# A change to a kernel

A Trainium2 kernel in Tile for eight cores. Each change is traced through the code before it is run; then its result is given, and at the end why.

## The inputs

From the reference program:

~~~python
kernel_name = 'mk_flamingo_gated_d1_seqx_r2_df3764'
~~~

The reference program's inputs, by name, type and shape, before any split over the cores:

~~~text
x: bfloat16 [16, 256, 512]
ctx_1024: bfloat16 [16, 256, 512]
g_xattn: bfloat16 [1]
g_ffn: bfloat16 [1]
L0_xattn_Wq: bfloat16 [512, 512]
L0_xattn_Wkv: bfloat16 [512, 1024]
L0_ffn_gate_w: bfloat16 [512, 8]
L0_ffn_gate_b: bfloat16 [8]
L0_ffn_w1: bfloat16 [8, 512, 512]
L0_ffn_b1: bfloat16 [8, 512]
L0_ffn_w2: bfloat16 [8, 512, 512]
L0_ffn_b2: bfloat16 [8, 512]
L0_ffn_w3: bfloat16 [8, 512, 512]
L0_ffn_b3: bfloat16 [8, 512]
~~~

## The kernel

This version passes the check below.

~~~python
from contextlib import ExitStack
from concourse import mybir
import concourse.bass as bass
from concourse.masks import make_identity
F32 = mybir.dt.float32
I32 = mybir.dt.int32
BF = mybir.dt.bfloat16
FH = mybir.dt.float16
AF = mybir.ActivationFunctionType
OP = mybir.AluOpType
AX = mybir.AxisListType
ET = mybir.EngineType
E = 8
SL = 56
BLK = 5 * SL
NCOL = 288
NG = 2
DC = 16 * SL
ALL = [list(range(8))]
def input_shard_spec():
    r = ("core_a", "core_b", "hbm")
    return {"x": (r, None, None), "ctx_1024": (r, None, None)}
def kernel(tc, ins, outs):
    nc = tc.nc
    out = outs[0][:].flatten_outer_dims()
    x = ins["x"][:].flatten_outer_dims()
    ctx = ins["ctx_1024"][:].flatten_outer_dims()
    scale = 512 ** -0.5
    with ExitStack() as st:
        cst = st.enter_context(tc.tile_pool(name="cst", bufs=1))
        sm = st.enter_context(tc.tile_pool(name="sm", bufs=4))
        ps = st.enter_context(tc.tile_pool(name="ps", bufs=1, space=bass.MemoryType.PSUM))
        def T(shape, dt, name):
            return cst.tile(shape, dt, name=name)
        def pmm(name="mm"):
            return ps.tile([128, 512], F32, tag="mm", name=name, bufs=5)
        def ptp(shape, dt):
            return ps.tile(shape, dt, tag="tp", name="tp", bufs=3)
        xs = T([128, 4, 512], BF, "xs")
        cs = T([128, 4, 512], BF, "cs")
        wq = T([128, 4, 512], BF, "wq")
        wkv = T([128, 4, 1024], BF, "wkv")
        gw = T([128, 4, 8], BF, "gw")
        g2 = T([128, 2], BF, "g2")
        brow = T([12, 128], BF, "brow")
        wkvd = ins["L0_xattn_Wkv"][:].rearrange("(c p) d -> p c d", p=128)
        def rows(t, b):
            return t[256 * b : 256 * b + 256, :].rearrange("(c p) d -> p c d", p=128)
        nc.sync.dma_start(out=cs[:, 0:2, :], in_=rows(ctx, 0))
        nc.scalar.dma_start(out=xs[:, 0:2, :], in_=rows(x, 0))
        nc.sync.dma_start(out=wkv[:, :, 0:512], in_=wkvd[:, :, 0:512])
        nc.scalar.dma_start(out=wq[:], in_=ins["L0_xattn_Wq"][:].rearrange("(c p) d -> p c d", p=128))
        nc.sync.dma_start(out=wkv[:, :, 512:1024], in_=wkvd[:, :, 512:1024])
        nc.sync.dma_start(out=xs[:, 2:4, :], in_=rows(x, 1))
        nc.sync.dma_start(out=cs[:, 2:4, :], in_=rows(ctx, 1))
        for i, n in enumerate(("g_xattn", "g_ffn")):
            nc.sync.dma_start(out=g2[:, i : i + 1], in_=ins[n][:].unsqueeze(0).to_broadcast([128, 1]))
        nc.sync.dma_start(out=gw[:], in_=ins["L0_ffn_gate_w"][:].rearrange("(c p) e -> p c e", p=128))
        pid = nc.sync.partition_id()
        for i, n in enumerate(("L0_ffn_b1", "L0_ffn_b2", "L0_ffn_b3")):
            nc.sync.dma_start(out=brow[4 * i : 4 * i + 4, :], in_=ins[n][:][bass.ds(pid, 1), :].rearrange("e (c p) -> (e c) p", p=128))
        W = {}
        for l in (1, 2, 3):
            W[l] = T([128, 4, 512], BF, f"w{l}")
            nc.sync.dma_start(out=W[l][:], in_=ins[f"L0_ffn_w{l}"][:][bass.ds(pid, 1), :, :].rearrange("e (c p) d -> p (e c) d", p=128))
        idf = T([128, 128], F32, "idf")
        idb = T([128, 128], BF, "idb")
        idh = T([128, 128], FH, "idh")
        make_identity(nc, idf[:])
        nc.vector.tensor_copy(out=idb[:], in_=idf[:])
        nc.vector.tensor_copy(out=idh[:], in_=idf[:])
        mhalf = T([128, 1], F32, "mhalf")
        nc.vector.memset(mhalf[:], -0.5)
        ones = T([128, 128], FH, "ones")
        half = T([128, 128], BF, "half")
        nc.vector.memset(ones[:], 1.0)
        nc.vector.memset(half[:], 0.5)
        upper = T([128, 128], BF, "upper")
        nc.gpsimd.affine_select(out=upper[:], in_=ones[:], pattern=[[1, 128]], compare_op=OP.is_gt, fill=0.0, base=0, channel_multiplier=-1)
        iota = T([128, SL], FH, "iota")
        nc.gpsimd.iota(iota[:], pattern=[[1, SL]], base=-1024, channel_multiplier=0, allow_small_or_imprecise_dtypes=True)
        tg = T([128, 2], F32, "tg")
        nc.scalar.activation(out=tg[:], in_=g2[:], func=AF.Tanh)
        dense, send, recv, every = [], [], [], []
        for b in range(2):
            dense.append(T([128, 5, DC], BF, f"dense{b}"))
            send.append(T([128, 8, 2, 5, SL], BF, f"send{b}"))
            recv.append(T([128, 8, 2, 5, SL], BF, f"recv{b}"))
            every.append(T([128, 8, 2, 512], BF, f"every{b}"))
            nc.gpsimd.memset(dense[b][:], 0.0)
        cnts = [T([128, 2, 8], I32, f"cnts{b}") for b in range(2)]
        rcnt = [T([128, 8, 2], I32, f"rcnt{b}") for b in range(2)]
        one16 = T([1, 16], F32, "one16")
        nc.vector.memset(one16[:], 1.0)
        indp = T([128, 4, 32], BF, "indp")
        nc.gpsimd.memset(indp[:], 0.0)
        indT = T([128, 128], BF, "indT")
        indall = T([128, 8, 128], BF, "indall")
        vacc = T([128, 4, 2 * NG], F32, "vacc")
        vown = T([128, 4], F32, "vown")
        vall = T([128, 8, 4], F32, "vall")
        vrep = T([128, 4, 4, 32], F32, "vrep")
        nc.gpsimd.memset(vrep[:], 0.0)
        bias = T([128, 3, 4], F32, "bias")
        nb3 = T([128, 4], F32, "nb3")
        h = T([128, 4, 512], FH, "h")
        hT = T([128, 4, 512], FH, "hT")
        cT = T([128, 4, 512], BF, "cT")
        qT = T([128, 4, 512], FH, "qT")
        kT = T([128, 4, 512], FH, "kT")
        v = T([128, 4, 512], FH, "v")
        P = T([128, 4, 256], FH, "P")
        PT = T([128, 2, 2, 256], FH, "PT")
        x1b = T([128, 4, 512], BF, "x1b")
        h2 = T([128, 4, 512], FH, "h2")
        h2T = T([128, 4, 512], FH, "h2T")
        ind = T([128, 4, 8], BF, "ind")
        cc = st.enter_context(tc.collective(
            replica_groups=ALL, sems=8, stream="all",
            shared_outs=[t[:] for t in (*recv, *every, *rcnt, indall, vall)]))
        def bcast(i, dst, src, **pat):
            inc = cc.remote_dma_broadcast_einops(dst, src, remote_sem=cc.sems[i], **pat)
            cc.wait_inc(cc.sems[i], inc, acquire=[dst])
        def layernorm(src, dst):
            st6 = sm.tile([128, 6], F32, tag="st6", name="st6")
            mv = sm.tile([128, 2], F32, tag="mv", name="mv")
            rs = sm.tile([128, 1], F32, tag="rs", name="rs")
            nc.vector.bn_stats(out=st6[:], in_=src)
            nc.vector.bn_aggr(out=mv[:], in_=st6[:])
            nc.vector.tensor_scalar(out=rs[:], in0=mv[:, 1:2], scalar1=1e-5, scalar2=None, op0=OP.add)
            nc.gpsimd.tensor_tensor(out=rs[:], in0=rs[:], in1=mhalf[:], op=OP.pow)
            nc.vector.tensor_scalar(out=dst, in0=src, scalar1=mv[:, 0:1], scalar2=rs[:], op0=OP.subtract, op1=OP.mult)
        def transpose4(src, dst, c, ident, dt, copy):
            pt = ptp([128, 4, 128], dt)
            for k in range(4):
                nc.tensor.transpose(pt[:, k, :], src[:, c, 128 * k : 128 * k + 128], ident[:])
            copy(out=dst[:, :, 128 * c : 128 * c + 128], in_=pt[:])
        def project(w, w0, src, dst, b, copy):
            for o2 in range(2):
                p = pmm()
                for j in range(2):
                    o = w0 + 128 * (2 * o2 + j)
                    for k in range(4):
                        nc.tensor.matmul(p[:, 256 * j : 256 * j + 256], lhsT=w[:, k, o : o + 128], rhs=src[:, k, 256 * b : 256 * b + 256], start=(k == 0), stop=(k == 3))
                copy(out=dst[:, 2 * o2 : 2 * o2 + 2, 256 * b : 256 * b + 256], in_=p[:].rearrange("p (j t) -> p j t", j=2))
        def attention(b):
            for c in (2 * b, 2 * b + 1):
                transpose4(cs, cT, c, idb, BF, nc.scalar.copy)
                layernorm(xs[:, c, :], h[:, c, :])
            project(wkv, 0, cT, kT, b, nc.scalar.copy)
            for c in (2 * b, 2 * b + 1):
                transpose4(h, hT, c, idh, FH, nc.vector.tensor_copy)
            project(wq, 0, hT, qT, b, nc.vector.tensor_copy)
            p = pmm("sc")
            nmx = sm.tile([128, 2], F32, tag="nmx", name="nmx")
            rsum = sm.tile([128, 2], F32, tag="rsum", name="rsum")
            for j in range(2):
                q = 2 * b + j
                for o in range(4):
                    nc.tensor.matmul(p[:, 256 * j : 256 * j + 256], lhsT=qT[:, o, 128 * q : 128 * q + 128], rhs=kT[:, o, 256 * b : 256 * b + 256], start=(o == 0), stop=(o == 3))
            nc.vector.reduce_max(out=nmx[:], in_=p[:].rearrange("p (j k) -> p j k", j=2), axis=AX.X)
            nc.vector.tensor_scalar_mul(out=nmx[:], in0=nmx[:], scalar1=-scale)
            for j in range(2):
                nc.scalar.activation(out=P[:, 2 * b + j, :], in_=p[:, 256 * j : 256 * j + 256], func=AF.Exp, bias=nmx[:, j : j + 1], scale=scale, accum_out=rsum[:, j : j + 1])
            for c in (2 * b, 2 * b + 1):
                pv = pmm("pv")
                for k in range(4):
                    nc.tensor.matmul(pv[:], lhsT=cT[:, k, 128 * c : 128 * c + 128], rhs=wkv[:, k, 512:1024], start=(k == 0), stop=(k == 3))
                nc.scalar.copy(out=v[:, c, :], in_=pv[:])
            nc.vector.reciprocal(out=rsum[:], in_=rsum[:])
            nc.vector.tensor_scalar_mul(out=rsum[:], in0=rsum[:], scalar1=tg[:, 0:1])
            pt = ptp([128, 2, 2, 128], FH)
            for k in range(2):
                for j in range(2):
                    nc.tensor.transpose(pt[:, k, j, :], P[:, 2 * b + j, 128 * k : 128 * k + 128], idh[:])
            nc.vector.tensor_copy(out=PT[:, b], in_=pt[:].rearrange("p k j q -> p k (j q)"))
            for j in range(2):
                q = 2 * b + j
                pa = pmm("pa")
                for k in range(2):
                    nc.tensor.matmul(pa[:], lhsT=PT[:, b, k, 128 * j : 128 * j + 128], rhs=v[:, 2 * b + k, :], start=(k == 0), stop=(k == 1))
                x1f = sm.tile([128, 512], F32, tag="x1f", name="x1f", bufs=2)
                nc.vector.scalar_tensor_tensor(out=x1f[:], in0=pa[:], scalar=rsum[:, j : j + 1], in1=xs[:, q, :], op0=OP.mult, op1=OP.add)
                nc.scalar.copy(out=x1b[:, q, :], in_=x1f[:])
                layernorm(x1f[:], h2[:, q, :])
        def gate(b):
            for c in (2 * b, 2 * b + 1):
                transpose4(h2, h2T, c, idh, FH, nc.scalar.copy)
            lg = pmm("lg")
            for k in range(4):
                nc.tensor.matmul(lg[0:8, 0:256], lhsT=gw[:, k, :], rhs=h2T[:, k, 256 * b : 256 * b + 256], start=(k == 0), stop=(k == 3))
            lmx = sm.tile([8, 1], F32, tag="lmx", name="lmx")
            ls = sm.tile([8, 1], F32, tag="ls", name="ls")
            pr = sm.tile([8, 256], F32, tag="pr", name="pr", bufs=2)
            nc.vector.reduce_max(out=lmx[:], in_=lg[0:8, 0:256], axis=AX.X)
            nc.vector.tensor_scalar_mul(out=lmx[:], in0=lmx[:], scalar1=-1.0)
            nc.scalar.activation(out=pr[:], in_=lg[0:8, 0:256], func=AF.Exp, bias=lmx[:], scale=1.0, accum_out=ls[:])
            nc.vector.reciprocal(out=ls[:], in_=ls[:])
            nc.vector.tensor_scalar_mul(out=pr[:], in0=pr[:], scalar1=ls[:])
            pp = ptp([128, 2, 8], F32)
            for j in range(2):
                nc.tensor.transpose(pp[:, j, :], pr[:, 128 * j : 128 * j + 128], idf[0:8, 0:8])
            prt = sm.tile([128, 2, 8], F32, tag="prt", name="prt")
            nc.vector.tensor_copy(out=prt[:], in_=pp[:])
            m8 = sm.tile([128, 2, 8], F32, tag="m8", name="m8")
            for j in range(2):
                nc.vector.max(out=m8[:, j, :], in_=prt[:, j, :])
            ib = ind[:, 2 * b : 2 * b + 2, :]
            nc.vector.tensor_tensor(out=ib, in0=prt[:], in1=m8[:, :, 1:2].to_broadcast([128, 2, 8]), op=OP.is_ge)
            wtok = sm.tile([128, 2, 8], FH, tag="wtok", name="wtok")
            nc.vector.tensor_tensor(out=wtok[:], in0=prt[:], in1=ib, op=OP.mult)
            nc.gpsimd.tensor_copy(out=indp[:, 2 * b : 2 * b + 2, 0:8], in_=ib)
            pc = ptp([128, 2, 2, 8], F32)
            nc.tensor.matmul(pc[:, 0], lhsT=upper[:], rhs=ib, start=True, stop=True)
            nc.tensor.matmul(pc[:, 1], lhsT=half[:], rhs=ib, start=True, stop=True)
            nc.vector.tensor_scalar(out=cnts[b][:], in0=pc[:, 1], scalar1=SL / 2, scalar2=0.25, op0=OP.min, op1=OP.add)
            pos = sm.tile([128, 2, 8], FH, tag="pos", name="pos")
            nc.vector.scalar_tensor_tensor(out=pos[:], in0=ib, scalar=-1024.0, in1=pc[:, 0], op0=OP.mult, op1=OP.add)
            bcast(b, rcnt[b][:], cnts[b][:], rearrange="R p c S -> S p R c")
            for j in range(2):
                c = 2 * b + j
                S = sm.tile([128, 8, SL], FH, tag="S", name="S", bufs=2)
                WS = sm.tile([128, 8, SL], FH, tag="WS", name="WS", bufs=2)
                nc.vector.tensor_tensor(out=S[:], in0=iota[:].unsqueeze(1).to_broadcast([128, 8, SL]), in1=pos[:, j, :].unsqueeze(2).to_broadcast([128, 8, SL]), op=OP.is_equal)
                nc.gpsimd.tensor_tensor(out=WS[:], in0=S[:], in1=wtok[:, j, :].unsqueeze(2).to_broadcast([128, 8, SL]), op=OP.mult)
                for k in range(5):
                    p = pmm("sel")
                    if k < 4:
                        nc.tensor.matmul(p[:, 0 : 8 * SL], lhsT=h2[:, c, 128 * k : 128 * k + 128], rhs=S[:], start=True, stop=True)
                    else:
                        nc.tensor.matmul(p[:, 0 : 8 * SL], lhsT=ones[:], rhs=WS[:], start=True, stop=True)
                    (nc.scalar.copy if k % 2 else nc.vector.tensor_copy)(out=send[b][:, :, j, k, :], in_=p[:, 0 : 8 * SL].rearrange("p (e s) -> p e s", e=8))
            fl = lambda t: t[:].rearrange("p r c k s -> p r (c k s)")
            bcast(2 + b, fl(recv[b]), fl(send[b]), rearrange="R p S f -> S p R f")
        def compact(b):
            inc = sm.tile([1, 16], F32, tag="inc", name="inc")
            off = sm.tile([1, 16], I32, tag="off", name="off")
            rc = rcnt[b][0:1].rearrange("p r c -> p (r c)")
            nc.vector.tensor_tensor_scan(out=inc[:], data0=one16[:], data1=rc, initial=0.0, op0=OP.mult, op1=OP.add)
            nc.vector.tensor_tensor(out=inc[:], in0=inc[:], in1=rc, op=OP.subtract)
            nc.vector.tensor_scalar_mul(out=off[:], in0=inc[:], scalar1=2.0)
            _, offs = nc.values_load_multi_w_load_instructions(off[:], engines=[ET.DVE], min_val=0, max_val=DC - SL, skip_runtime_bounds_check_because="a sum of at most 15 counts, each clipped to SL")
            for i in range(16):
                nc.vector.tensor_copy(out=dense[b][:, :, bass.ds(offs[i], SL)], in_=recv[b][:, i // 2, i % 2])
        def experts(b):
            d = dense[b]
            h1 = [sm.tile([128, 4, NG * NCOL], BF, tag=f"h{l}", name=f"h{l}", bufs=2) for l in range(2)]
            wsum = sm.tile([128, 1], F32, tag="wsum", name="wsum")
            for l in range(2):
                src = (d, h1[0])[l]
                for g in range(NG):
                    for o in range(4):
                        p = pmm("ff")
                        for k in range(4):
                            nc.tensor.matmul(p[:, 0:NCOL], lhsT=W[l + 1][:, k, 128 * o : 128 * o + 128], rhs=src[:, k, NCOL * g : NCOL * g + NCOL], start=(k == 0), stop=(k == 3))
                        nc.scalar.activation(out=h1[l][:, o, NCOL * g : NCOL * g + NCOL], in_=p[:, 0:NCOL], func=AF.Relu, bias=bias[:, l, o : o + 1], scale=1.0)
            for g in range(NG):
                for o in range(4):
                    p = pmm("ff")
                    for k in range(4):
                        nc.tensor.matmul(p[:, 0:NCOL], lhsT=W[3][:, k, 128 * o : 128 * o + 128], rhs=h1[1][:, k, NCOL * g : NCOL * g + NCOL], start=(k == 0), stop=(k == 3))
                    junk = sm.tile([128, NCOL], BF, tag="junk", name="junk")
                    nc.vector.scalar_tensor_tensor(out=junk[:], in0=p[:, 0:NCOL], scalar=nb3[:, o : o + 1], in1=d[:, 4, NCOL * g : NCOL * g + NCOL], op0=OP.max, op1=OP.mult, accum_out=vacc[:, o, NG * b + g : NG * b + g + 1])
            nc.vector.reduce_sum(out=wsum[:], in_=d[:, 4, 0 : NG * NCOL], axis=AX.X)
            return wsum
        attention(0)
        bT = ptp([128, 12], BF)
        nc.tensor.transpose(bT[:], brow[:], idb[0:12, 0:12])
        nc.scalar.copy(out=bias[:].rearrange("p l c -> p (l c)"), in_=bT[:])
        nc.scalar.mul(out=nb3[:], in_=bT[:, 8:12], mul=-1.0)
        gate(0)
        attention(1)
        compact(0)
        gate(1)
        pit = ptp([128, 128], BF)
        nc.tensor.transpose(pit[:], indp[:].rearrange("p c e -> p (c e)"), idb[:])
        nc.scalar.copy(out=indT[:], in_=pit[:])
        bcast(4, indall[:], indT[:], repeat="R p f -> S p R f")
        for b in range(2):
            bcast(5 + b, every[b][:].rearrange("p r c d -> p r (c d)"), x1b[:, 2 * b : 2 * b + 2, :].rearrange("p c d -> p (c d)"), repeat="R p f -> S p R f")
        ws0 = experts(0)
        compact(1)
        ws1 = experts(1)
        wst = sm.tile([128, 1], F32, tag="wst", name="wst")
        nc.vector.tensor_add(out=wst[:], in0=ws0[:], in1=ws1[:])
        nc.vector.reduce_sum(out=vown[:], in_=vacc[:], axis=AX.X)
        nc.vector.scalar_tensor_tensor(out=vown[:], in0=bias[:, 2, :], scalar=wst[:], in1=vown[:], op0=OP.mult, op1=OP.add)
        bcast(7, vall[:], vown[:], repeat="R p f -> S p R f")
        nc.vector.tensor_copy(out=vrep[:, :, :, 0:8], in_=vall[:].rearrange("p e o -> p o e").unsqueeze(2).to_broadcast([128, 4, 4, 8]))
        vp = pmm("vp")
        for o in range(4):
            nc.tensor.transpose(vp[:, 128 * o : 128 * o + 128], vrep[:, o].rearrange("p g e -> p (g e)"), idf[:])
        vb = T([128, 512], BF, "vb")
        nc.vector.tensor_scalar_mul(out=vb[:], in0=vp[:], scalar1=tg[:, 1:2])
        for r in range(8):
            for c in range(4):
                i = 4 * r + c
                po = pmm("po")
                ob = sm.tile([128, 512], BF, tag="ob", name="ob", bufs=6)
                xr = every[c // 2][:, r, c % 2, :]
                nc.tensor.matmul(po[:], lhsT=indall[32 * c : 32 * c + 32, r, :], rhs=vb[32 * c : 32 * c + 32, :], start=True, stop=(i % 2 == 0))
                if i % 2 == 0:
                    nc.vector.tensor_tensor(out=ob[:], in0=po[:], in1=xr, op=OP.add)
                else:
                    nc.tensor.matmul(po[:], lhsT=idb[:], rhs=xr, start=False, stop=True)
                    nc.scalar.copy(out=ob[:], in_=po[:])
                t0 = 512 * r + 128 * c
                nc.sync.dma_start(out=out[t0 : t0 + 128, :], in_=ob[:])
~~~

## The check

Each version is built for the chip and then run in the instruction-level simulator with its race detector on. The run must end, and the outputs must be finite and agree with the reference within bounds. A version can fail by a data race, a semaphore race, a deadlock, NaN or inf, wrong values, a read of memory that it has not written, or a refusal by the build. The simulator fills memory that was never written with NaN and refuses most reads of bytes that still belong to an earlier tile. Tile gives a tile its slot at its first write; tiles of one tag take their slots in the order in which the code first writes them, while other ready work may be reordered; a deadlock over slots is found when the kernel is built.

## Change 1, to the kernel above

~~~diff
--- before.py
+++ after.py
@@ -13,9 +13,8 @@
 E = 8
 SL = 56
 BLK = 5 * SL
-NCOL = 288
-NG = 2
-DC = 16 * SL
+NCOL = 296
+DC = 8 * SL
 ALL = [list(range(8))]
 def input_shard_spec():
     r = ("core_a", "core_b", "hbm")
@@ -33,9 +32,9 @@
         def T(shape, dt, name):
             return cst.tile(shape, dt, name=name)
         def pmm(name="mm"):
-            return ps.tile([128, 512], F32, tag="mm", name=name, bufs=5)
+            return ps.tile([128, 512], F32, tag="mm", name=name, bufs=6)
         def ptp(shape, dt):
-            return ps.tile(shape, dt, tag="tp", name="tp", bufs=3)
+            return ps.tile(shape, dt, tag="tp", name="tp", bufs=2)
         xs = T([128, 4, 512], BF, "xs")
         cs = T([128, 4, 512], BF, "cs")
         wq = T([128, 4, 512], BF, "wq")
@@ -50,11 +49,11 @@
         nc.scalar.dma_start(out=xs[:, 0:2, :], in_=rows(x, 0))
         nc.sync.dma_start(out=wkv[:, :, 0:512], in_=wkvd[:, :, 0:512])
         nc.scalar.dma_start(out=wq[:], in_=ins["L0_xattn_Wq"][:].rearrange("(c p) d -> p c d", p=128))
-        nc.sync.dma_start(out=wkv[:, :, 512:1024], in_=wkvd[:, :, 512:1024])
-        nc.sync.dma_start(out=xs[:, 2:4, :], in_=rows(x, 1))
         nc.sync.dma_start(out=cs[:, 2:4, :], in_=rows(ctx, 1))
         for i, n in enumerate(("g_xattn", "g_ffn")):
-            nc.sync.dma_start(out=g2[:, i : i + 1], in_=ins[n][:].unsqueeze(0).to_broadcast([128, 1]))
+            nc.scalar.dma_start(out=g2[:, i : i + 1], in_=ins[n][:].unsqueeze(0).to_broadcast([128, 1]))
+        nc.sync.dma_start(out=xs[:, 2:4, :], in_=rows(x, 1))
+        nc.sync.dma_start(out=wkv[:, :, 512:1024], in_=wkvd[:, :, 512:1024])
         nc.sync.dma_start(out=gw[:], in_=ins["L0_ffn_gate_w"][:].rearrange("(c p) e -> p c e", p=128))
         pid = nc.sync.partition_id()
         for i, n in enumerate(("L0_ffn_b1", "L0_ffn_b2", "L0_ffn_b3")):
@@ -69,8 +68,6 @@
         make_identity(nc, idf[:])
         nc.vector.tensor_copy(out=idb[:], in_=idf[:])
         nc.vector.tensor_copy(out=idh[:], in_=idf[:])
-        mhalf = T([128, 1], F32, "mhalf")
-        nc.vector.memset(mhalf[:], -0.5)
         ones = T([128, 128], FH, "ones")
         half = T([128, 128], BF, "half")
         nc.vector.memset(ones[:], 1.0)
@@ -80,27 +77,32 @@
         iota = T([128, SL], FH, "iota")
         nc.gpsimd.iota(iota[:], pattern=[[1, SL]], base=-1024, channel_multiplier=0, allow_small_or_imprecise_dtypes=True)
         tg = T([128, 2], F32, "tg")
-        nc.scalar.activation(out=tg[:], in_=g2[:], func=AF.Tanh)
+        tgm = T([128, 4], F32, "tgm")
+        nc.vector.memset(tgm[:], 0.0)
+        m8 = [T([128, 2, 8], F32, f"m8{b}") for b in range(2)]
         dense, send, recv, every = [], [], [], []
         for b in range(2):
-            dense.append(T([128, 5, DC], BF, f"dense{b}"))
             send.append(T([128, 8, 2, 5, SL], BF, f"send{b}"))
             recv.append(T([128, 8, 2, 5, SL], BF, f"recv{b}"))
             every.append(T([128, 8, 2, 512], BF, f"every{b}"))
-            nc.gpsimd.memset(dense[b][:], 0.0)
+            dense.append([T([128, 5, DC], BF, f"dense{b}{j}") for j in range(2)])
         cnts = [T([128, 2, 8], I32, f"cnts{b}") for b in range(2)]
         rcnt = [T([128, 8, 2], I32, f"rcnt{b}") for b in range(2)]
-        one16 = T([1, 16], F32, "one16")
-        nc.vector.memset(one16[:], 1.0)
+        one8 = T([1, 8], F32, "one8")
+        nc.vector.memset(one8[:], 1.0)
         indp = T([128, 4, 32], BF, "indp")
+        vrep = T([128, 4, 4, 32], F32, "vrep")
         nc.gpsimd.memset(indp[:], 0.0)
+        nc.gpsimd.memset(vrep[:], 0.0)
+        for b in range(2):
+            for j in range(2):
+                nc.gpsimd.memset(dense[b][j][:, :, 0:NCOL], 0.0)
         indT = T([128, 128], BF, "indT")
         indall = T([128, 8, 128], BF, "indall")
-        vacc = T([128, 4, 2 * NG], F32, "vacc")
+        vacc = T([128, 4, 4], F32, "vacc")
         vown = T([128, 4], F32, "vown")
         vall = T([128, 8, 4], F32, "vall")
-        vrep = T([128, 4, 4, 32], F32, "vrep")
-        nc.gpsimd.memset(vrep[:], 0.0)
+        wsum = T([128, 4], F32, "wsum")
         bias = T([128, 3, 4], F32, "bias")
         nb3 = T([128, 4], F32, "nb3")
         h = T([128, 4, 512], FH, "h")
@@ -111,198 +113,300 @@
         v = T([128, 4, 512], FH, "v")
         P = T([128, 4, 256], FH, "P")
         PT = T([128, 2, 2, 256], FH, "PT")
+        dg = T([128, 4, 128], FH, "dg")
         x1b = T([128, 4, 512], BF, "x1b")
         h2 = T([128, 4, 512], FH, "h2")
         h2T = T([128, 4, 512], FH, "h2T")
         ind = T([128, 4, 8], BF, "ind")
+        wtok = T([128, 4, 8], FH, "wtok")
+        st.enter_context(tc.manual_schedule(engines={ET.PE, ET.Activation, ET.DVE, ET.Pool}))
         cc = st.enter_context(tc.collective(
             replica_groups=ALL, sems=8, stream="all",
             shared_outs=[t[:] for t in (*recv, *every, *rcnt, indall, vall)]))
         def bcast(i, dst, src, **pat):
             inc = cc.remote_dma_broadcast_einops(dst, src, remote_sem=cc.sems[i], **pat)
             cc.wait_inc(cc.sems[i], inc, acquire=[dst])
-        def layernorm(src, dst):
-            st6 = sm.tile([128, 6], F32, tag="st6", name="st6")
-            mv = sm.tile([128, 2], F32, tag="mv", name="mv")
-            rs = sm.tile([128, 1], F32, tag="rs", name="rs")
-            nc.vector.bn_stats(out=st6[:], in_=src)
-            nc.vector.bn_aggr(out=mv[:], in_=st6[:])
-            nc.vector.tensor_scalar(out=rs[:], in0=mv[:, 1:2], scalar1=1e-5, scalar2=None, op0=OP.add)
-            nc.gpsimd.tensor_tensor(out=rs[:], in0=rs[:], in1=mhalf[:], op=OP.pow)
-            nc.vector.tensor_scalar(out=dst, in0=src, scalar1=mv[:, 0:1], scalar2=rs[:], op0=OP.subtract, op1=OP.mult)
+        def mmgroup(out, pairs):
+            for i, (l, r) in enumerate(pairs):
+                nc.tensor.matmul(out, lhsT=l, rhs=r, start=(i == 0), stop=(i == len(pairs) - 1))
+        def stats(srcs, name):
+            st6 = sm.tile([128, 2, 6], F32, tag="st6", name="st6")
+            mv = sm.tile([128, 2, 2], F32, tag="mv", name="mv")
+            rs = sm.tile([128, 2], F32, tag="rs", name="rs")
+            for j in range(2):
+                nc.vector.bn_stats(out=st6[:, j, :], in_=srcs[j])
+                nc.vector.bn_aggr(out=mv[:, j, :], in_=st6[:, j, :])
+            nc.gpsimd.tensor_scalar(out=rs[:], in0=mv[:, :, 1], scalar1=1e-5, scalar2=-0.5, op0=OP.add, op1=OP.pow)
+            return mv, rs
+        def normalize(dst, src, mv, rs, j):
+            nc.vector.tensor_scalar(out=dst, in0=src, scalar1=mv[:, j, 0:1], scalar2=rs[:, j : j + 1], op0=OP.subtract, op1=OP.mult)
         def transpose4(src, dst, c, ident, dt, copy):
             pt = ptp([128, 4, 128], dt)
             for k in range(4):
                 nc.tensor.transpose(pt[:, k, :], src[:, c, 128 * k : 128 * k + 128], ident[:])
             copy(out=dst[:, :, 128 * c : 128 * c + 128], in_=pt[:])
-        def project(w, w0, src, dst, b, copy):
+        def trC(c):
+            transpose4(cs, cT, c, idb, BF, nc.scalar.copy)
+        def ln1(b):
+            mv, rs = stats([xs[:, 2 * b + j, :] for j in range(2)], "l")
+            for j in range(2):
+                normalize(h[:, 2 * b + j, :], xs[:, 2 * b + j, :], mv, rs, j)
+        def trH(c):
+            transpose4(h, hT, c, idh, FH, nc.vector.tensor_copy)
+        def proj(w, src, dst, b, o2, copy):
+            p = pmm()
+            for j in range(2):
+                o = 128 * (2 * o2 + j)
+                mmgroup(p[:, 256 * j : 256 * j + 256], [(w[:, k, o : o + 128], src[:, k, 256 * b : 256 * b + 256]) for k in range(4)])
+            copy(out=dst[:, 2 * o2 : 2 * o2 + 2, 256 * b : 256 * b + 256], in_=p[:].rearrange("p (j t) -> p j t", j=2))
+        def K(b):
             for o2 in range(2):
-                p = pmm()
-                for j in range(2):
-                    o = w0 + 128 * (2 * o2 + j)
-                    for k in range(4):
-                        nc.tensor.matmul(p[:, 256 * j : 256 * j + 256], lhsT=w[:, k, o : o + 128], rhs=src[:, k, 256 * b : 256 * b + 256], start=(k == 0), stop=(k == 3))
-                copy(out=dst[:, 2 * o2 : 2 * o2 + 2, 256 * b : 256 * b + 256], in_=p[:].rearrange("p (j t) -> p j t", j=2))
-        def attention(b):
-            for c in (2 * b, 2 * b + 1):
-                transpose4(cs, cT, c, idb, BF, nc.scalar.copy)
-                layernorm(xs[:, c, :], h[:, c, :])
-            project(wkv, 0, cT, kT, b, nc.scalar.copy)
-            for c in (2 * b, 2 * b + 1):
-                transpose4(h, hT, c, idh, FH, nc.vector.tensor_copy)
-            project(wq, 0, hT, qT, b, nc.vector.tensor_copy)
+                proj(wkv, cT, kT, b, o2, nc.scalar.copy)
+        def Q(b):
+            proj(wq, hT, qT, b, 0, nc.vector.tensor_copy)
+            proj(wq, hT, qT, b, 1, nc.scalar.copy)
+        def SC(b):
             p = pmm("sc")
             nmx = sm.tile([128, 2], F32, tag="nmx", name="nmx")
             rsum = sm.tile([128, 2], F32, tag="rsum", name="rsum")
             for j in range(2):
                 q = 2 * b + j
-                for o in range(4):
-                    nc.tensor.matmul(p[:, 256 * j : 256 * j + 256], lhsT=qT[:, o, 128 * q : 128 * q + 128], rhs=kT[:, o, 256 * b : 256 * b + 256], start=(o == 0), stop=(o == 3))
+                mmgroup(p[:, 256 * j : 256 * j + 256], [(qT[:, o, 128 * q : 128 * q + 128], kT[:, o, 256 * b : 256 * b + 256]) for o in range(4)])
             nc.vector.reduce_max(out=nmx[:], in_=p[:].rearrange("p (j k) -> p j k", j=2), axis=AX.X)
             nc.vector.tensor_scalar_mul(out=nmx[:], in0=nmx[:], scalar1=-scale)
             for j in range(2):
                 nc.scalar.activation(out=P[:, 2 * b + j, :], in_=p[:, 256 * j : 256 * j + 256], func=AF.Exp, bias=nmx[:, j : j + 1], scale=scale, accum_out=rsum[:, j : j + 1])
-            for c in (2 * b, 2 * b + 1):
-                pv = pmm("pv")
-                for k in range(4):
-                    nc.tensor.matmul(pv[:], lhsT=cT[:, k, 128 * c : 128 * c + 128], rhs=wkv[:, k, 512:1024], start=(k == 0), stop=(k == 3))
-                nc.scalar.copy(out=v[:, c, :], in_=pv[:])
             nc.vector.reciprocal(out=rsum[:], in_=rsum[:])
-            nc.vector.tensor_scalar_mul(out=rsum[:], in0=rsum[:], scalar1=tg[:, 0:1])
-            pt = ptp([128, 2, 2, 128], FH)
+            for j in range(2):
+                nc.vector.tensor_scalar(out=dg[:, 2 * b + j, :], in0=idh[:], scalar1=rsum[:, j : j + 1], scalar2=tg[:, 0:1], op0=OP.mult, op1=OP.mult)
+        def V(c):
+            p = pmm("pv")
+            mmgroup(p[:], [(cT[:, k, 128 * c : 128 * c + 128], wkv[:, k, 512:1024]) for k in range(4)])
+            nc.scalar.copy(out=v[:, c, :], in_=p[:])
+        def PTr(b):
+            pt = ptp([128, 2, 2, 128], F32)
             for k in range(2):
                 for j in range(2):
-                    nc.tensor.transpose(pt[:, k, j, :], P[:, 2 * b + j, 128 * k : 128 * k + 128], idh[:])
-            nc.vector.tensor_copy(out=PT[:, b], in_=pt[:].rearrange("p k j q -> p k (j q)"))
+                    nc.tensor.matmul(pt[:, k, j, :], lhsT=P[:, 2 * b + j, 128 * k : 128 * k + 128], rhs=dg[:, 2 * b + j, :], start=True, stop=True)
+            nc.scalar.copy(out=PT[:, b, 0], in_=pt[:, 0].rearrange("p j q -> p (j q)"))
+            nc.vector.tensor_copy(out=PT[:, b, 1], in_=pt[:, 1].rearrange("p j q -> p (j q)"))
+        def PV(b):
+            pas = []
             for j in range(2):
                 q = 2 * b + j
                 pa = pmm("pa")
-                for k in range(2):
-                    nc.tensor.matmul(pa[:], lhsT=PT[:, b, k, 128 * j : 128 * j + 128], rhs=v[:, 2 * b + k, :], start=(k == 0), stop=(k == 1))
-                x1f = sm.tile([128, 512], F32, tag="x1f", name="x1f", bufs=2)
-                nc.vector.scalar_tensor_tensor(out=x1f[:], in0=pa[:], scalar=rsum[:, j : j + 1], in1=xs[:, q, :], op0=OP.mult, op1=OP.add)
-                nc.scalar.copy(out=x1b[:, q, :], in_=x1f[:])
-                layernorm(x1f[:], h2[:, q, :])
-        def gate(b):
-            for c in (2 * b, 2 * b + 1):
-                transpose4(h2, h2T, c, idh, FH, nc.scalar.copy)
+                mmgroup(pa[:], [(idb[:], xs[:, q, :])] + [(PT[:, b, k, 128 * j : 128 * j + 128], v[:, 2 * b + k, :]) for k in range(2)])
+                pas.append(pa)
+            return pas
+        def ln2(b, pas):
+            mv, rs = stats([p[:] for p in pas], "m")
+            nm = sm.tile([128, 1], F32, tag="nm", name="nm")
+            nc.vector.tensor_scalar(out=nm[:], in0=mv[:, 1, 0:1], scalar1=rs[:, 1:2], scalar2=-1.0, op0=OP.mult, op1=OP.mult)
+            normalize(h2[:, 2 * b, :], pas[0][:], mv, rs, 0)
+            nc.scalar.activation(out=h2[:, 2 * b + 1, :], in_=pas[1][:], func=AF.Identity, bias=nm[:], scale=rs[:, 1:2])
+        def x1copy(b, pas):
+            for j in range(2):
+                nc.scalar.copy(out=x1b[:, 2 * b + j, :], in_=pas[j][:])
+        def trH2(b):
+            transpose4(h2, h2T, 2 * b, idh, FH, nc.scalar.copy)
+            transpose4(h2, h2T, 2 * b + 1, idh, FH, nc.vector.tensor_copy)
+        def LG(b):
             lg = pmm("lg")
-            for k in range(4):
-                nc.tensor.matmul(lg[0:8, 0:256], lhsT=gw[:, k, :], rhs=h2T[:, k, 256 * b : 256 * b + 256], start=(k == 0), stop=(k == 3))
+            mmgroup(lg[0:8, 0:256], [(gw[:, k, :], h2T[:, k, 256 * b : 256 * b + 256]) for k in range(4)])
             lmx = sm.tile([8, 1], F32, tag="lmx", name="lmx")
             ls = sm.tile([8, 1], F32, tag="ls", name="ls")
             pr = sm.tile([8, 256], F32, tag="pr", name="pr", bufs=2)
-            nc.vector.reduce_max(out=lmx[:], in_=lg[0:8, 0:256], axis=AX.X)
-            nc.vector.tensor_scalar_mul(out=lmx[:], in0=lmx[:], scalar1=-1.0)
+            d8 = sm.tile([8, 8], F32, tag="d8", name="d8")
+            nc.vector.reduce_max(out=lmx[:], in_=lg[0:8, 0:256], axis=AX.X, negate=True)
             nc.scalar.activation(out=pr[:], in_=lg[0:8, 0:256], func=AF.Exp, bias=lmx[:], scale=1.0, accum_out=ls[:])
             nc.vector.reciprocal(out=ls[:], in_=ls[:])
-            nc.vector.tensor_scalar_mul(out=pr[:], in0=pr[:], scalar1=ls[:])
+            nc.vector.tensor_scalar_mul(out=d8[:], in0=idf[0:8, 0:8], scalar1=ls[:])
+            return pr, d8
+        def PR(b, pr, d8):
             pp = ptp([128, 2, 8], F32)
             for j in range(2):
-                nc.tensor.transpose(pp[:, j, :], pr[:, 128 * j : 128 * j + 128], idf[0:8, 0:8])
+                nc.tensor.matmul(pp[:, j, :], lhsT=pr[:, 128 * j : 128 * j + 128], rhs=d8[:], start=True, stop=True)
             prt = sm.tile([128, 2, 8], F32, tag="prt", name="prt")
+            sel = sm.tile([128, 2, 8], F32, tag="selm", name="selm")
             nc.vector.tensor_copy(out=prt[:], in_=pp[:])
-            m8 = sm.tile([128, 2, 8], F32, tag="m8", name="m8")
-            for j in range(2):
-                nc.vector.max(out=m8[:, j, :], in_=prt[:, j, :])
+            for j in range(2):
+                nc.vector.max(out=m8[b][:, j, :], in_=prt[:, j, :])
+            nc.vector.memset(m8[b][:, :, 2:8], -1.0)
+            for j in range(2):
+                nc.vector.match_replace(out=sel[:, j, :], in_to_replace=m8[b][:, j, :], in_values=prt[:, j, :], imm_value=-2.0)
             ib = ind[:, 2 * b : 2 * b + 2, :]
-            nc.vector.tensor_tensor(out=ib, in0=prt[:], in1=m8[:, :, 1:2].to_broadcast([128, 2, 8]), op=OP.is_ge)
-            wtok = sm.tile([128, 2, 8], FH, tag="wtok", name="wtok")
-            nc.vector.tensor_tensor(out=wtok[:], in0=prt[:], in1=ib, op=OP.mult)
+            nc.vector.tensor_scalar(out=ib, in0=sel[:], scalar1=-1.5, scalar2=None, op0=OP.is_lt)
+            nc.vector.tensor_tensor(out=wtok[:, 2 * b : 2 * b + 2, :], in0=prt[:], in1=ib, op=OP.mult)
             nc.gpsimd.tensor_copy(out=indp[:, 2 * b : 2 * b + 2, 0:8], in_=ib)
+        def POS(b):
+            ib = ind[:, 2 * b : 2 * b + 2, :]
             pc = ptp([128, 2, 2, 8], F32)
             nc.tensor.matmul(pc[:, 0], lhsT=upper[:], rhs=ib, start=True, stop=True)
             nc.tensor.matmul(pc[:, 1], lhsT=half[:], rhs=ib, start=True, stop=True)
-            nc.vector.tensor_scalar(out=cnts[b][:], in0=pc[:, 1], scalar1=SL / 2, scalar2=0.25, op0=OP.min, op1=OP.add)
             pos = sm.tile([128, 2, 8], FH, tag="pos", name="pos")
             nc.vector.scalar_tensor_tensor(out=pos[:], in0=ib, scalar=-1024.0, in1=pc[:, 0], op0=OP.mult, op1=OP.add)
+            Ss = []
+            for j in range(2):
+                S = sm.tile([128, 8, SL], FH, tag="S", name="S", bufs=2)
+                nc.vector.tensor_tensor(out=S[:], in0=iota[:].unsqueeze(1).to_broadcast([128, 8, SL]), in1=pos[:, j, :].unsqueeze(2).to_broadcast([128, 8, SL]), op=OP.is_equal)
+                Ss.append(S)
+                if j == 0:
+                    nc.vector.tensor_scalar(out=cnts[b][:], in0=pc[:, 1], scalar1=SL / 2, scalar2=0.25, op0=OP.min, op1=OP.add)
             bcast(b, rcnt[b][:], cnts[b][:], rearrange="R p c S -> S p R c")
-            for j in range(2):
-                c = 2 * b + j
-                S = sm.tile([128, 8, SL], FH, tag="S", name="S", bufs=2)
-                WS = sm.tile([128, 8, SL], FH, tag="WS", name="WS", bufs=2)
-                nc.vector.tensor_tensor(out=S[:], in0=iota[:].unsqueeze(1).to_broadcast([128, 8, SL]), in1=pos[:, j, :].unsqueeze(2).to_broadcast([128, 8, SL]), op=OP.is_equal)
-                nc.gpsimd.tensor_tensor(out=WS[:], in0=S[:], in1=wtok[:, j, :].unsqueeze(2).to_broadcast([128, 8, SL]), op=OP.mult)
-                for k in range(5):
-                    p = pmm("sel")
-                    if k < 4:
-                        nc.tensor.matmul(p[:, 0 : 8 * SL], lhsT=h2[:, c, 128 * k : 128 * k + 128], rhs=S[:], start=True, stop=True)
-                    else:
-                        nc.tensor.matmul(p[:, 0 : 8 * SL], lhsT=ones[:], rhs=WS[:], start=True, stop=True)
-                    (nc.scalar.copy if k % 2 else nc.vector.tensor_copy)(out=send[b][:, :, j, k, :], in_=p[:, 0 : 8 * SL].rearrange("p (e s) -> p e s", e=8))
+            return Ss
+        def SEL(b, j, S):
+            c = 2 * b + j
+            for k in range(5):
+                p = pmm("sel")
+                if k < 4:
+                    nc.tensor.matmul(p[:, 0 : 8 * SL], lhsT=h2[:, c, 128 * k : 128 * k + 128], rhs=S[:], start=True, stop=True)
+                else:
+                    for e in range(8):
+                        nc.tensor.matmul(p[:, SL * e : SL * e + SL], lhsT=wtok[:, c, e : e + 1].to_broadcast([128, 128]), rhs=S[:, e, :], start=True, stop=True)
+                (nc.vector.tensor_copy if k % 2 else nc.scalar.copy)(out=send[b][:, :, j, k, :], in_=p[:, 0 : 8 * SL].rearrange("p (e s) -> p e s", e=8))
+        def SEND(b):
             fl = lambda t: t[:].rearrange("p r c k s -> p r (c k s)")
             bcast(2 + b, fl(recv[b]), fl(send[b]), rearrange="R p S f -> S p R f")
-        def compact(b):
-            inc = sm.tile([1, 16], F32, tag="inc", name="inc")
-            off = sm.tile([1, 16], I32, tag="off", name="off")
-            rc = rcnt[b][0:1].rearrange("p r c -> p (r c)")
-            nc.vector.tensor_tensor_scan(out=inc[:], data0=one16[:], data1=rc, initial=0.0, op0=OP.mult, op1=OP.add)
-            nc.vector.tensor_tensor(out=inc[:], in0=inc[:], in1=rc, op=OP.subtract)
-            nc.vector.tensor_scalar_mul(out=off[:], in0=inc[:], scalar1=2.0)
-            _, offs = nc.values_load_multi_w_load_instructions(off[:], engines=[ET.DVE], min_val=0, max_val=DC - SL, skip_runtime_bounds_check_because="a sum of at most 15 counts, each clipped to SL")
-            for i in range(16):
-                nc.vector.tensor_copy(out=dense[b][:, :, bass.ds(offs[i], SL)], in_=recv[b][:, i // 2, i % 2])
+        def X1(b):
+            bcast(5 + b, every[b][:].rearrange("p r c d -> p r (c d)"), x1b[:, 2 * b : 2 * b + 2, :].rearrange("p c d -> p (c d)"), repeat="R p f -> S p R f")
+        def offsets(b):
+            offs = []
+            for j in range(2):
+                inc = sm.tile([1, 8], F32, tag="inc", name="inc")
+                off = sm.tile([1, 8], I32, tag="off", name="off")
+                rc = rcnt[b][0:1, :, j]
+                nc.vector.tensor_tensor_scan(out=inc[:], data0=one8[:], data1=rc, initial=0.0, op0=OP.mult, op1=OP.add)
+                nc.vector.memset(off[:, 0:1], 0)
+                nc.vector.tensor_scalar_mul(out=off[:, 1:8], in0=inc[:, 0:7], scalar1=2.0)
+                offs.append(off)
+            return offs
+        def compact(b, j, off):
+            eng, et = ((nc.vector, ET.DVE), (nc.gpsimd, ET.Pool))[j]
+            _, rg = nc.values_load_multi_w_load_instructions(off[:], engines=[et], min_val=0, max_val=DC - SL, skip_runtime_bounds_check_because="a sum of at most 7 counts, each clipped to SL")
+            for r in range(8):
+                dst = dense[b][j][:, :, 0:SL] if r == 0 else dense[b][j][:, :, bass.ds(rg[r], SL)]
+                eng.tensor_copy(out=dst, in_=recv[b][:, r, j])
+        def layer(l, src, dst, g):
+            for o in range(4):
+                p = pmm("ff")
+                mmgroup(p[:, 0:NCOL], [(W[l + 1][:, k, 128 * o : 128 * o + 128], src[:, k, 0:NCOL]) for k in range(4)])
+                nc.scalar.activation(out=dst[:, o, :], in_=p[:, 0:NCOL], func=AF.Relu, bias=bias[:, l, o : o + 1], scale=1.0)
+        def layer3(src, w, g):
+            for o in range(4):
+                p = pmm("ff")
+                mmgroup(p[:, 0:NCOL], [(W[3][:, k, 128 * o : 128 * o + 128], src[:, k, 0:NCOL]) for k in range(4)])
+                junk = sm.tile([128, NCOL], BF, tag="junk", name="junk")
+                nc.vector.scalar_tensor_tensor(out=junk[:], in0=p[:, 0:NCOL], scalar=nb3[:, o : o + 1], in1=w, op0=OP.max, op1=OP.mult, accum_out=vacc[:, o, g : g + 1])
         def experts(b):
-            d = dense[b]
-            h1 = [sm.tile([128, 4, NG * NCOL], BF, tag=f"h{l}", name=f"h{l}", bufs=2) for l in range(2)]
-            wsum = sm.tile([128, 1], F32, tag="wsum", name="wsum")
-            for l in range(2):
-                src = (d, h1[0])[l]
-                for g in range(NG):
-                    for o in range(4):
-                        p = pmm("ff")
-                        for k in range(4):
-                            nc.tensor.matmul(p[:, 0:NCOL], lhsT=W[l + 1][:, k, 128 * o : 128 * o + 128], rhs=src[:, k, NCOL * g : NCOL * g + NCOL], start=(k == 0), stop=(k == 3))
-                        nc.scalar.activation(out=h1[l][:, o, NCOL * g : NCOL * g + NCOL], in_=p[:, 0:NCOL], func=AF.Relu, bias=bias[:, l, o : o + 1], scale=1.0)
-            for g in range(NG):
-                for o in range(4):
-                    p = pmm("ff")
-                    for k in range(4):
-                        nc.tensor.matmul(p[:, 0:NCOL], lhsT=W[3][:, k, 128 * o : 128 * o + 128], rhs=h1[1][:, k, NCOL * g : NCOL * g + NCOL], start=(k == 0), stop=(k == 3))
-                    junk = sm.tile([128, NCOL], BF, tag="junk", name="junk")
-                    nc.vector.scalar_tensor_tensor(out=junk[:], in0=p[:, 0:NCOL], scalar=nb3[:, o : o + 1], in1=d[:, 4, NCOL * g : NCOL * g + NCOL], op0=OP.max, op1=OP.mult, accum_out=vacc[:, o, NG * b + g : NG * b + g + 1])
-            nc.vector.reduce_sum(out=wsum[:], in_=d[:, 4, 0 : NG * NCOL], axis=AX.X)
-            return wsum
-        attention(0)
+            hs = [[sm.tile([128, 4, NCOL], BF, tag=f"h{l}{j}", name=f"h{l}{j}", bufs=1) for j in range(2)] for l in range(2)]
+            for j in range(2):
+                layer(0, dense[b][j], hs[0][j], j)
+            for j in range(2):
+                layer(1, hs[0][j], hs[1][j], j)
+            for j in range(2):
+                layer3(hs[1][j], dense[b][j][:, 4, 0:NCOL], 2 * b + j)
+                nc.vector.reduce_sum(out=wsum[:, 2 * b + j : 2 * b + j + 1], in_=dense[b][j][:, 4, 0:NCOL], axis=AX.X)
+        nc.scalar.activation(out=tg[:], in_=g2[:], func=AF.Tanh)
+        trC(0)
+        trC(1)
+        ln1(0)
+        K(0)
+        trH(0)
+        trH(1)
+        Q(0)
+        trC(2)
+        trC(3)
+        ln1(1)
+        SC(0)
+        V(0)
+        V(1)
+        K(1)
+        PTr(0)
+        trH(2)
+        trH(3)
+        pa0 = PV(0)
+        ln2(0, pa0)
+        Q(1)
+        x1copy(0, pa0)
+        SC(1)
+        trH2(0)
+        V(2)
+        lg0 = LG(0)
+        V(3)
         bT = ptp([128, 12], BF)
         nc.tensor.transpose(bT[:], brow[:], idb[0:12, 0:12])
         nc.scalar.copy(out=bias[:].rearrange("p l c -> p (l c)"), in_=bT[:])
         nc.scalar.mul(out=nb3[:], in_=bT[:, 8:12], mul=-1.0)
-        gate(0)
-        attention(1)
-        compact(0)
-        gate(1)
+        PR(0, *lg0)
+        PTr(1)
+        S0 = POS(0)
+        pa1 = PV(1)
+        SEL(0, 0, S0[0])
+        ln2(1, pa1)
+        SEL(0, 1, S0[1])
+        SEND(0)
+        x1copy(1, pa1)
+        X1(0)
+        trH2(1)
+        lg1 = LG(1)
+        PR(1, *lg1)
+        S1 = POS(1)
+        off0 = offsets(0)
+        compact(0, 1, off0[1])
+        SEL(1, 0, S1[0])
+        SEL(1, 1, S1[1])
+        SEND(1)
+        compact(0, 0, off0[0])
         pit = ptp([128, 128], BF)
         nc.tensor.transpose(pit[:], indp[:].rearrange("p c e -> p (c e)"), idb[:])
         nc.scalar.copy(out=indT[:], in_=pit[:])
         bcast(4, indall[:], indT[:], repeat="R p f -> S p R f")
-        for b in range(2):
-            bcast(5 + b, every[b][:].rearrange("p r c d -> p r (c d)"), x1b[:, 2 * b : 2 * b + 2, :].rearrange("p c d -> p (c d)"), repeat="R p f -> S p R f")
-        ws0 = experts(0)
-        compact(1)
-        ws1 = experts(1)
+        X1(1)
+        experts(0)
+        off1 = offsets(1)
+        compact(1, 1, off1[1])
+        compact(1, 0, off1[0])
+        experts(1)
+        for c in range(4):
+            nc.vector.tensor_copy(out=tgm[32 * c : 32 * c + 32, c : c + 1], in_=tg[32 * c : 32 * c + 32, 1:2])
         wst = sm.tile([128, 1], F32, tag="wst", name="wst")
-        nc.vector.tensor_add(out=wst[:], in0=ws0[:], in1=ws1[:])
+        nc.vector.reduce_sum(out=wst[:], in_=wsum[:], axis=AX.X)
         nc.vector.reduce_sum(out=vown[:], in_=vacc[:], axis=AX.X)
         nc.vector.scalar_tensor_tensor(out=vown[:], in0=bias[:, 2, :], scalar=wst[:], in1=vown[:], op0=OP.mult, op1=OP.add)
         bcast(7, vall[:], vown[:], repeat="R p f -> S p R f")
+        def xr(i):
+            c, r = divmod(i, 8)
+            return every[c // 2][:, r, c % 2, :]
+        def start(i):
+            po = pmm("po")
+            nc.tensor.matmul(po[:], lhsT=idb[:], rhs=xr(i), start=True, stop=False)
+            return po
+        onact = [i % 2 == 1 or i in (10, 20) for i in range(32)]
+        ahead = {}
+        for i in (1, 3, 5, 7):
+            ahead[i] = start(i)
         nc.vector.tensor_copy(out=vrep[:, :, :, 0:8], in_=vall[:].rearrange("p e o -> p o e").unsqueeze(2).to_broadcast([128, 4, 4, 8]))
-        vp = pmm("vp")
+        vp = ps.tile([128, 512], F32, tag="tp", name="vp", bufs=2)
         for o in range(4):
             nc.tensor.transpose(vp[:, 128 * o : 128 * o + 128], vrep[:, o].rearrange("p g e -> p (g e)"), idf[:])
-        vb = T([128, 512], BF, "vb")
-        nc.vector.tensor_scalar_mul(out=vb[:], in0=vp[:], scalar1=tg[:, 1:2])
-        for r in range(8):
-            for c in range(4):
-                i = 4 * r + c
+        vb = T([128, 4, 512], BF, "vb")
+        for c in range(4):
+            if c % 2 == 0:
+                nc.vector.tensor_scalar_mul(out=vb[:, c, :], in0=vp[:], scalar1=tgm[:, c : c + 1])
+            else:
+                nc.scalar.activation(out=vb[:, c, :], in_=vp[:], func=AF.Copy, scale=tgm[:, c : c + 1])
+        for i in range(32):
+            c, r = divmod(i, 8)
+            if i % 2 == 0:
+                ob = sm.tile([128, 2, 512], BF, tag="ob", name="ob", bufs=6)
+            if onact[i]:
+                po = ahead.pop(i) if i in ahead else start(i)
+                nc.tensor.matmul(po[:], lhsT=indall[:, r, :], rhs=vb[:, c, :], start=False, stop=True)
+                nc.scalar.copy(out=ob[:, i % 2, :], in_=po[:])
+            else:
                 po = pmm("po")
-                ob = sm.tile([128, 512], BF, tag="ob", name="ob", bufs=6)
-                xr = every[c // 2][:, r, c % 2, :]
-                nc.tensor.matmul(po[:], lhsT=indall[32 * c : 32 * c + 32, r, :], rhs=vb[32 * c : 32 * c + 32, :], start=True, stop=(i % 2 == 0))
-                if i % 2 == 0:
-                    nc.vector.tensor_tensor(out=ob[:], in0=po[:], in1=xr, op=OP.add)
-                else:
-                    nc.tensor.matmul(po[:], lhsT=idb[:], rhs=xr, start=False, stop=True)
-                    nc.scalar.copy(out=ob[:], in_=po[:])
-                t0 = 512 * r + 128 * c
-                nc.sync.dma_start(out=out[t0 : t0 + 128, :], in_=ob[:])
+                nc.tensor.matmul(po[:], lhsT=indall[:, r, :], rhs=vb[:, c, :], start=True, stop=True)
+                nc.vector.tensor_tensor(out=ob[:, i % 2, :], in0=po[:], in1=xr(i), op=OP.add)
+            if i % 2:
+                dst = out.rearrange("(r c p) d -> p r c d", r=8, c=4)[:, r - 1 : r + 1, c, :]
+                nc.sync.dma_start(out=dst, in_=ob[:])
~~~

### Trace

1. Hunks in order.
   - Constants: `NCOL` 288→296, `NG` dropped, `DC` 896→448.
   - PSUM tags: "mm" 5→6 bufs, "tp" 3→2.
   - Loads: `xs`, `cs`, `wkv` and `g2` are reordered; `g2` moves to the scalar queue.
   - Constant tiles: `mhalf` goes; `tgm`, persistent `m8`, `one8`, `wsum`, `dg`, `wtok` come. `dense` is now four tiles, zeroed only over `0:NCOL`.
   - `tc.manual_schedule` on PE, Activation, DVE, Pool.
   - Bodies split into stages; rsqrt on Pool `tensor_scalar`; softmax scaling through diagonal matmuls; residual added on PE; top-2 by `match_replace`; weight rows by a broadcast `lhsT`; compaction split between DVE and Pool; a new tail with `ahead`, masked `vb` and two-row-block stores.

2. PSUM space. 6+2 slots of one 2 KiB bank make 8 banks. The largest "tp" tiles are `[128, 2, 2, 128]` F32 and `vp` `[128, 512]` F32, 2048 bytes each. It fits exactly.

3. SBUF growth. `ob` adds 6×1024=6144 bytes, `vb` 3072, `dg` 1024; `WS` gives back 1792. The h tags go from 2×2×4608=18432 to 4×2368=9472. `dense` stays at 4×4480=17920. The net is near zero, so no sum is needed.

4. Does a held "mm" tile stall the fixed order? `PV(1)` holds two slots until `x1copy(1)`, and ten "sel" tiles pass between. Four slots remain for them; each sel tile is freed by its own copy, coded before the next needs it. Slots come from a free pool, not a fixed rotation, so sel number 5 takes a freed one and not a `pa` slot. `pa0` holds two while `Q(1)` takes two. At the tail `ahead` holds four (i=1,3,5,7); i=0 takes a fifth, i=2 a sixth or the freed one. At i=9 all four ahead tiles have been popped. No cycle there.

5. The other tags. "tp" tiles are consumed inside their own stage (`pp` in `PR`, `pc` in `POS`). "S" has two bufs: `POS(1)` needs both after `SEL(0,1,...)`, which is coded earlier. The h tags with bufs=1 are rewritten by `experts(1)` after every reader in `experts(0)`. "off" has two of four in use at once. All releases lie earlier in code order.

6. Do stages read a tile before its writer? `tg` is written first on ScalarE, before `SC(0)` uses `tg[:, 0:1]`. `dg` is written in `SC`, before `PTr`. `V(0)`, `V(1)` precede `PV(0)`; `V(2)`, `V(3)` precede `PV(1)`. `trH(2)`, `trH(3)` precede `Q(1)`; `K(1)` precedes `SC(1)`. `bias` and `nb3` precede `experts(0)`. Closed.

7. Attention arithmetic. `PTr` forms sum over p of P[p,k]·dg[p,q] = P[q,k]·rsum[q]·tg, the scaled transpose. `PV` starts with `idb` times `xs` over all 512 columns, then adds two fp16 products, so `pa` holds the residual sum. `ln2` on block 1 computes rs·x − mean·rs through `nm`. These agree with the earlier formula.

8. Engine legality. `nc.gpsimd.tensor_scalar` reads `mv[:, :, 1]` and writes `rs`, both SBUF; Pool never touches `pas`. `bn_stats` reads PSUM on VectorE, one tensor input. The two pointer scalars of `dg` are both fp32. `max` plus the `match_replace` inputs are SBUF. Closed.

9. PSUM collisions. `PTr` reads one bank from both engines: `nc.scalar.copy(out=PT[:, b, 0]` and `nc.vector.tensor_copy(out=PT[:, b, 1]`. The `vb` loop does the same with `vp`. The Trainium skill's PSUM page makes even read against read on one bank and quadrant an error. Does anything order them? Each pair reads one tile, and Tile orders any two engines on one bank within a tensor. Closed; the cost is only time.

10. Flags in shared banks. `PTr`, `PR`, `POS` and the eight weight matmuls use `start=True, stop=True` on disjoint columns. The Trainium skill's PSUM page says the first flag clears bits, not data; none of these groups accumulates afterwards. In `SC`, group j=0 ends before j=1 starts. `ahead` groups sit in separate banks. Closed.

11. Top-2. `max` sorts; slots 2:8 become −1; `match_replace` turns the two largest of `prt` to −2, and no probability is −1. `is_lt` −1.5 then marks exactly two. `d8` scales row e of `pr` by `ls`, so `prt` holds normalized values. `wtok` and `indp` are written from them.

12. Weight row. `lhsT=wtok[:, c, e : e + 1].to_broadcast([128, 128])` against `S[:, e, :]` gives the weight on every output partition, columns 56e to 56e+55, last 392:448. It equals the removed `ones` times `WS`.

13. Compaction. Counts are rounded-up halves. `off[0]=0`, `off[1:8]=2*inc[0:7]`; the maximum is 7×56=392=`DC - SL`. For r=0 columns 0:56 are written, for r=4 (counts of 32) 128:184, for r=7 224:280. Each later copy overwrites the zero tail of the previous one. Are columns 296:448 read unwritten? Readers use `0:NCOL` only, and that part was zeroed by `nc.gpsimd.memset(dense[b][j][:, :, 0:NCOL], 0.0)`. Closed.

14. Is 296 enough? Eight chunks of about 32 give 256, plus about 4 of rounding; the margin is 36, against a random spread near 14. Overflow on some expert and block is possible. It would drop a few columns out of roughly 1024 in a summed vector, which then meets the gate; the effect would be small. This depends on data not printed.

15. Pool's consecutive overlapping copies stay in the same partitions, hence on the same Q7 core, and Tile places a wait between overlapping writes to one tile. The stale-read warning concerns a different core's partitions. `recv` is acquired by `cc.wait_inc(..., acquire=[dst])`, and DVE and Pool write different `dense` tiles. Closed.

16. Semaphores. Indices 0–7 are each used once, in the same order on every core. `SEND(0)` precedes `compact(0, 1, ...)`, and `SEND(1)` precedes `offsets(1)` and its compactions. Every wait follows its own send on all eight cores. No cross-core cycle shows.

17. Tail. `tgm` is zero outside partitions 32c..32c+31 of column c, so `vb[:, c, :]` masks the other blocks, and the full 128-row `indall[:, r, :]` product gives block c only. `vrep` and `indp` padding is zeroed. The `ob` halves are both written before the store: i=1 stores r 0:2 of c=0; i=17 stores r 0:2 of c=2; i=31 stores r 6:8 of c=3. Items 10 and 20 take the ScalarE path and still fill half 0. All 32 blocks are stored once.

18. `vacc` columns 2b+j cover 0..3, and so do those of `wsum`; both reductions read only written bytes. `AF.Copy` with a pointer `scale` is a form the ScalarE page allows, with an immediate bias.

19. No fault was established. The riskiest access is the long hold of `pa1` across ten "sel" tiles, closed by four remaining free slots; next is the 296-column limit, where an overflow loses little. The builder's treatment of `manual_schedule` and of `match_replace` operands is unprinted. The forecast is a pass.

Verdict before the run: it passes the check (chance of passing: 77 in 100).

### Result

The version was refused by the build.

~~~text
AssertionError: tensor_scalar on nc.gpsimd: op0=add and op1=pow must each be one of bypass, add, subtract, mult, max, min, is_equal, is_gt, is_ge, is_le, is_lt, the Pool engine's TENSOR_SCALAR op set (neuron-cc: NCC_IXCG966 "Instruction engine check failed (Pool)"; a bit-vector op pair is a Vector-engine-only form there, NCC_IBIR766). not_equal and the bit-vector ops run on nc.vector.tensor_scalar; divide, pow, mod and abs_max on neither engine's tensor_scalar
~~~

## Trying a fix

The message refuses a `tensor_scalar` on `nc.gpsimd` whose `op0=add` is in the Pool engine's set and whose `op1=pow` is not. The only such line is in `stats`: `nc.gpsimd.tensor_scalar(out=rs[:], ..., scalar2=-0.5, op0=OP.add, op1=OP.pow)`. The change set it off by folding two instructions of `layernorm` into one and dropping `mhalf`. For this line, step 8 looked only at where the operands lie. The message also bars `pow` from VectorE's `tensor_scalar`, so moving the fused line there is no cure. A repair can supply the add as a legal op and the power in a form that the passing kernel built: Pool `tensor_tensor` against a tile of -0.5. As `rs` now has two columns, `mhalf` gets two. No other printed `tensor_scalar` uses `pow`, and no other one runs on Pool.

~~~diff
--- before.py
+++ after.py
@@ -69,4 +69,6 @@
         nc.vector.tensor_copy(out=idb[:], in_=idf[:])
         nc.vector.tensor_copy(out=idh[:], in_=idf[:])
+        mhalf = T([128, 2], F32, "mhalf")
+        nc.vector.memset(mhalf[:], -0.5)
         ones = T([128, 128], FH, "ones")
         half = T([128, 128], BF, "half")
@@ -137,5 +139,6 @@
                 nc.vector.bn_stats(out=st6[:, j, :], in_=srcs[j])
                 nc.vector.bn_aggr(out=mv[:, j, :], in_=st6[:, j, :])
-            nc.gpsimd.tensor_scalar(out=rs[:], in0=mv[:, :, 1], scalar1=1e-5, scalar2=-0.5, op0=OP.add, op1=OP.pow)
+            nc.vector.tensor_scalar(out=rs[:], in0=mv[:, :, 1], scalar1=1e-5, scalar2=None, op0=OP.add)
+            nc.gpsimd.tensor_tensor(out=rs[:], in0=rs[:], in1=mhalf[:], op=OP.pow)
             return mv, rs
         def normalize(dst, src, mv, rs, j):
~~~

Both instructions use the ops and engines of the passing kernel, now on `[128, 2]`. All operands are in SBUF, `mhalf` is written before use, and it costs 32 bytes per partition. The add precedes the power in code order and Tile places the wait, so no cycle is added. The refusal came at build, so later faults may be hidden: `match_replace`, `manual_schedule` or the 296-column limit. A pass is more likely than not. Chance of passing: 66 in 100.

The patched version passed the check.

The run confirms that the build accepts the patched `stats` and that the outputs agree with the reference; the patched version was not run on a chip. The patch cures the fault. It gives up only the fusion of the add and the power into one Pool instruction, and so brings back one VectorE instruction and the tile `mhalf` for each `stats` call to read. The split into stages, the manual schedule and the new tail all stay.

## Why change 1 failed

The rule comes from the message: on `nc.gpsimd`, each op of a `tensor_scalar` must be one that the Pool engine's form accepts. An op that the engine runs in one instruction form need not exist in another. Before the change, the power in `layernorm` ran as a Pool `tensor_tensor` with its exponent in `mhalf`, and the addition of 1e-5 was a separate VectorE `tensor_scalar`, so no `tensor_scalar` carried `pow`.

On a chip. The build refuses this version, so no program exists and nothing reaches a chip.

The trace in hindsight. Step 8 went wrong. It took up the very line, "`nc.gpsimd.tensor_scalar` reads `mv[:, :, 1]` and writes `rs`, both SBUF", and closed it on memory alone, so that `op1=OP.pow` is allowed there was assumed. The diff gave the hint: it replaced a `tensor_tensor` whose exponent came from `mhalf`, a tile kept only for that purpose, by an immediate exponent in another instruction. Step 19 carried the miss into the forecast: it named `manual_schedule` and `match_replace` as the builder's unprinted points and left out this line. The patched version passed with both of them in place.

Step 3's printed figures are right, but it left out the removed `x1f`, so its "near zero" is off. `send`, `recv` and `every` do not change. `ob`, `vb` and `dg` add 10240 bytes, while `WS` gives back 1792, the h tags 8960 and `x1f` (two buffers of 2048 bytes) 4096. The net is about −4608 before small tiles, so the step's conclusion that space is not a risk holds.

Step 14's spread near 14 is what 1024 tokens give if each picks an expert with chance 2 in 8, an assumption about the data that nothing printed confirms. The pass of the patched version with the same `NCOL` shows only that these inputs stay within bounds.

To carry over. When a change fuses two instructions or moves an op to another instruction form, check each `op0` and `op1` against the set that this engine's form accepts, as well as the operands' memory. A passing `tensor_tensor` with `pow` on `nc.gpsimd` does not show that `tensor_scalar` takes `pow`.
